# A change to a kernel

A Trainium2 kernel in Tile for eight cores. Each change is traced through the code before it is run; then its result is given, and at the end why.

## The inputs

From the reference program:

~~~python
kernel_name = 'mk_seq_postln_d1_jaxref_r8_c61703'
_drawn_inputs = setup_float32
def setup_float32(seed: int=0):
    np.random.seed(seed)
    _w = jnp.asarray
    def _L0_attn_setup():
        import jax, jax.numpy as jnp
        import numpy as np
        D_MODEL = 256
        N_HEADS = 16
        HEAD_DIM = D_MODEL // N_HEADS
        ROPE_THETA = 10000.0
        BATCH = 2
        SEQ_LEN = 256
        def _apply_rope(x):
            S = x.shape[2]
            inv_freq = 1.0 / ROPE_THETA ** (jnp.arange(0, HEAD_DIM, 2, dtype=jnp.float32) / HEAD_DIM)
            t = jnp.arange(S, dtype=jnp.float32)
            freqs = jnp.outer(t, inv_freq)
            cos = jnp.cos(freqs)
            sin = jnp.sin(freqs)
            x1 = x[..., 0::2]
            x2 = x[..., 1::2]
            rot = jnp.stack([x1 * cos - x2 * sin, x1 * sin + x2 * cos], axis=-1)
            return rot.reshape(x.shape)
        key = jax.random.key(0)
        ks = jax.random.split(key, 5)
        scale = 1.0 / np.sqrt(D_MODEL)
        x = jax.random.normal(ks[0], (BATCH, SEQ_LEN, D_MODEL), dtype=jnp.float32)
        Wq = jax.random.normal(ks[1], (D_MODEL, D_MODEL), dtype=jnp.float32) * scale
        Wk = jax.random.normal(ks[2], (D_MODEL, D_MODEL), dtype=jnp.float32) * scale
        Wv = jax.random.normal(ks[3], (D_MODEL, D_MODEL), dtype=jnp.float32) * scale
        Wo = jax.random.normal(ks[4], (D_MODEL, D_MODEL), dtype=jnp.float32) * scale
        return {'x': x, 'Wq': Wq, 'Wk': Wk, 'Wv': Wv, 'Wo': Wo}
    _L0_attn_in = _L0_attn_setup()
    def _L0_ffn_setup():
        import jax, jax.numpy as jnp
        import numpy as np
        def _sparsify_2to4(h):
            B, S, I = h.shape
            g = h.reshape(B, S, I // 4, 4)
            a = jnp.abs(g)
            _, idx = jax.lax.top_k(a, 2)
            pos = jnp.arange(4)
            mask = (pos == idx[..., 0:1]) | (pos == idx[..., 1:2])
            return (g * mask.astype(g.dtype)).reshape(B, S, I)
        key = jax.random.key(0)
        k1, k2, k3, k4 = jax.random.split(key, 4)
        B, S, H, I = (4, 256, 256, 1024)
        x = jax.random.normal(k1, (B, S, H), dtype=jnp.float32)
        w_gate = jax.random.normal(k2, (H, I), dtype=jnp.float32) / np.sqrt(H)
        w_up = jax.random.normal(k3, (H, I), dtype=jnp.float32) / np.sqrt(H)
        w_down = jax.random.normal(k4, (I, H), dtype=jnp.float32) / np.sqrt(I)
        return {'x': x, 'w_gate': w_gate, 'w_up': w_up, 'w_down': w_down}
    _L0_ffn_in = _L0_ffn_setup()
    _d = {'L0_attn_x': _L0_attn_in['x'], 'L0_attn_Wq': _L0_attn_in['Wq'], 'L0_attn_Wk': _L0_attn_in['Wk'], 'L0_attn_Wv': _L0_attn_in['Wv'], 'L0_attn_Wo': _L0_attn_in['Wo'], 'L0_ffn_w_gate': _L0_ffn_in['w_gate'], 'L0_ffn_w_up': _L0_ffn_in['w_up'], 'L0_ffn_w_down': _L0_ffn_in['w_down']}
    _x0 = _d['L0_attn_x']
    _d['L0_attn_x'] = jax.random.normal(jax.random.fold_in(jax.random.key(0), 1), (8, 512, 256), dtype=_x0.dtype)
    del _x0
    return _d
def setup_float32(seed=0):
    import zlib
    import numpy as np
    out = dict(_drawn_inputs(seed))
    spreads = {}
    factors = {}
    for name, (base, spread) in spreads.items():
        noise = np.random.default_rng([zlib.crc32(name.encode()), seed]).standard_normal(out[name].shape)
        drawn = base * np.exp(spread * noise) if base else spread * noise
        out[name] = jnp.asarray(drawn.astype(out[name].dtype))
    for name, factor in factors.items():
        out[name] = (out[name] * factor).astype(out[name].dtype)
    return out
def setup_inputs():
    return {k: jnp.asarray(v).astype(jnp.bfloat16) for k, v in setup_float32(0).items()}
~~~

## The kernel

This version passes the check below.

~~~python
import ml_dtypes
import numpy as np
import concourse.bass as bass
from concourse import mybir
from concourse.libnrt import CoreAddress, get_dma_mask_from_physical, logical_to_physical_core_id
BF = mybir.dt.bfloat16
F32 = mybir.dt.float32
ALU = mybir.AluOpType
ACT = mybir.ActivationFunctionType
S, D, NH, HD, I = 512, 256, 16, 16, 1024
NB = 4
def input_shard_spec():
    return {"L0_attn_x": (("core_a", "core_b", "hbm"), None, None)}
def _tables():
    inv = 1.0 / 10000.0 ** (np.arange(0, HD, 2, dtype=np.float64) / HD)
    ang = np.arange(S, dtype=np.float64)[None, :] * inv[:, None]
    cos = np.repeat(np.cos(ang), 2, axis=0)
    sin = np.repeat(np.sin(ang), 2, axis=0)
    rope = np.tile(np.concatenate([cos, sin], 0), (4, 1))
    d = np.zeros((32, 32))
    for j in range(8):
        e, o = 2 * j, 2 * j + 1
        ke = [(e, 1.0), (16 + o, -1.0)]
        ko = [(16 + e, 1.0), (o, 1.0)]
        for src, v in ke:
            d[src, e] += v
            d[src, 16 + o] -= v
        for src, v in ko:
            d[src, o] += v
            d[src, 16 + e] += v
    dd = np.zeros((128, 128))
    for h in range(4):
        dd[32 * h : 32 * h + 32, 32 * h : 32 * h + 32] = d
    return np.concatenate([np.eye(128), dd, rope], 1).astype(ml_dtypes.bfloat16)
def kernel(tc, ins, outs):
    nc = tc.nc
    x, out = ins["L0_attn_x"], outs[0]
    P = 128
    import contextlib
    with contextlib.ExitStack() as st:
        cst = st.enter_context(tc.sbuf_pool(name="cst", bufs=1))
        wk = st.enter_context(tc.sbuf_pool(name="wk", bufs=4))
        pp = st.enter_context(tc.sbuf_pool(name="pp", bufs=1))
        pS = st.enter_context(tc.psum_pool(name="pS", bufs=2))
        pG = st.enter_context(tc.psum_pool(name="pG", bufs=1))
        tab = nc.inline_tensor(_tables(), name="tabs")
        consts = cst.tile([P, 768], BF, name="consts")
        ident, dmat, rope = consts[:, 0:128], consts[:, 128:256], consts[:, 256:768]
        xs = cst.tile([P, NB, D], BF, name="xs")
        wq = cst.tile([P, 2, D], BF, name="wq")
        wkk = cst.tile([P, 2, D], BF, name="wkk")
        wv = cst.tile([P, 2, D], BF, name="wv")
        wo = cst.tile([P, 2, D], BF, name="wo")
        wg = cst.tile([P, 2, I], BF, name="wg")
        wu = cst.tile([P, 2, I], BF, name="wu")
        wd = cst.tile([P, 2, 4, D], BF, name="wd")
        def rows(nm):
            return ins["L0_" + nm][:, :].rearrange("(b p) d -> p b d", p=P)
        nc.sync.dma_start(consts[:, 0:256], tab[:, 0:256])
        nc.scalar.dma_start(xs[:], x[0].rearrange("(b p) d -> p b d", p=P))
        nc.sync.dma_start(wkk[:], rows("attn_Wk"))
        nc.scalar.dma_start(wq[:], rows("attn_Wq"))
        nc.sync.dma_start(consts[:, 256:768], tab[:, 256:768])
        nc.sync.dma_start(wv[:], rows("attn_Wv"))
        nc.sync.dma_start(wo[:], rows("attn_Wo"))
        nc.sync.dma_start(wg[:], rows("ffn_w_gate"))
        nc.sync.dma_start(wu[:], rows("ffn_w_up"))
        nc.sync.dma_start(wd[:], ins["L0_ffn_w_down"][:, :].rearrange("(a j r) h -> j a r h", j=P, r=4))
        vaug = cst.tile([P, NB, NH, HD + 1], BF, name="vaug")
        qm = cst.tile([P, 4, 4, S], BF, name="qm")
        U32 = mybir.dt.uint32
        nc.vector.memset(qm[:, :, :, 0:P].bitcast(U32), 0)
        nc.vector.memset(qm[:, :, :, P:S].bitcast(U32), 0)
        nc.gpsimd.memset(vaug[:, :, :, HD : HD + 1], 1.0)
        kd = cst.tile([P, 4, S], BF, name="kd")
        mhalf = cst.tile([P, 1], F32, name="mhalf")
        nc.gpsimd.memset(mhalf[:], -0.5)
        xT = cst.tile([P, 2, S], BF, name="xT")
        wqT = cst.tile([P, 2, 2 * D], BF, name="wqT")
        wkT = cst.tile([P, 2, 2 * D], BF, name="wkT")
        wvT = cst.tile([P, 2, D], BF, name="wvT")
        woT = cst.tile([P, 2, D], BF, name="woT")
        def copy(eng, o, i):
            if eng is nc.scalar:
                eng.copy(o, i)
            else:
                eng.tensor_copy(o, i)
        def transpose_w(dst, src, blks, eng):
            n = len(blks)
            ps = pS.tile([P, 2, n * P], BF, name="tps", tag="s")
            for k, b in enumerate(blks):
                for ib in range(2):
                    nc.tensor.transpose(ps[:, ib, k * P : (k + 1) * P], src[:, b, ib * P : (ib + 1) * P], ident)
            if dst.shape[2] == 2 * n * P:
                for ib in range(2):
                    o4 = dst[:, ib].rearrange("p (h t r) -> p h t r", t=2, r=HD)
                    i4 = ps[:, ib].rearrange("p (h r) -> p h r", r=HD).unsqueeze(2).to_broadcast([P, NH, 2, HD])
                    copy(nc.scalar if ib else nc.vector, o4, i4)
            else:
                copy(eng, dst, ps[:])
        transpose_w(xT[:, :, 0:P], xs, [0], nc.vector)
        transpose_w(wkT, wkk, [0, 1], None)
        transpose_w(wqT, wq, [0, 1], None)
        ropeb = rope.rearrange("p (b q) -> p b q", b=NB)
        def proj0():
            sl = slice(0, P)
            rp = ropeb[:, 0:1, :].to_broadcast([P, 4, P])
            kps = pS.tile([P, 4, P], F32, name="kps", tag="s")
            for g in range(4):
                for ib in range(2):
                    nc.tensor.matmul(kps[:, g, :], wkT[:, ib, g * P : (g + 1) * P], xT[:, ib, sl], start=ib == 0, stop=ib == 1)
            kx = wk.tile([P, 4, P], BF, name="kx")
            nc.vector.tensor_mul(kx[:], kps[:], rp)
            qps = pS.tile([P, 4, P], F32, name="qps", tag="s")
            for g in range(4):
                for ib in range(2):
                    nc.tensor.matmul(qps[:, g, :], wqT[:, ib, g * P : (g + 1) * P], xT[:, ib, sl], start=ib == 0, stop=ib == 1)
            kps2 = pS.tile([P, 4, P], F32, name="kps2", tag="s")
            nc.tensor.matmul(kps2[:], dmat, kx[:], start=True, stop=True)
            nc.scalar.copy(kd[:, :, sl], kps2[:])
            qx = wk.tile([P, 4, P], BF, name="qx")
            nc.vector.tensor_mul(qx[:], qps[:], rp)
            for hl in range(4):
                r = slice(32 * hl, 32 * hl + 32)
                nc.vector.tensor_copy(qm[r, :, hl, sl], qx[r, :, :])
        R = S - P
        qxr = cst.tile([P, 4, R], BF, name="qxr")
        def proj_rest(gp):
            gs = slice(2 * gp, 2 * gp + 2)
            rp = rope[:, P:S].unsqueeze(1).to_broadcast([P, 2, R])
            kps = pS.tile([P, 2, S], F32, name="kps", tag="s")
            for t in range(2):
                g = 2 * gp + t
                for ib in range(2):
                    nc.tensor.matmul(kps[:, t, 0:R], wkT[:, ib, g * P : (g + 1) * P], xT[:, ib, P:S], start=ib == 0, stop=ib == 1)
            kx = wk.tile([P, 2, R], BF, name="kxr")
            nc.vector.tensor_mul(kx[:], kps[:, :, 0:R], rp)
            qps = pS.tile([P, 2, S], F32, name="qps", tag="s")
            for t in range(2):
                g = 2 * gp + t
                for ib in range(2):
                    nc.tensor.matmul(qps[:, t, 0:R], wqT[:, ib, g * P : (g + 1) * P], xT[:, ib, P:S], start=ib == 0, stop=ib == 1)
            kps2 = pS.tile([P, 2, S], F32, name="kps2", tag="s")
            for t in range(2):
                nc.tensor.matmul(kps2[:, t, 0:R], dmat, kx[:, t], start=True, stop=True)
            nc.scalar.copy(kd[:, gs, P:S], kps2[:, :, 0:R])
            nc.vector.tensor_mul(qxr[:, gs], qps[:, :, 0:R], rp)
            for hl in range(4):
                r = slice(32 * hl, 32 * hl + 32)
                nc.sync.dma_start(qm[r, gs, hl, P:S], qxr[r, gs, :])
        def vproj(blk):
            sl = slice(blk * P, (blk + 1) * P)
            vps = pS.tile([P, D], F32, name="vps", tag="s")
            for ib in range(2):
                nc.tensor.matmul(vps[:], xT[:, ib, sl], wvT[:, ib, :], start=ib == 0, stop=ib == 1)
            nc.scalar.copy(vaug[:, blk, :, 0:HD], vps[:].rearrange("p (h r) -> p h r", h=NH))
        own = pp.tile([P, NB, D], BF, name="own")
        gat = pp.tile([P, NB, 8, D], BF, name="gat")
        def layernorm(ps, dst, tg):
            zb = wk.tile([P, D], BF, name="zb" + tg)
            stt = wk.tile([P, 6], F32, name="stt" + tg)
            mv = wk.tile([P, 2], F32, name="mv" + tg)
            rs = wk.tile([P, 1], F32, name="rs" + tg)
            ve = wk.tile([P, 1], F32, name="ve" + tg)
            nc.scalar.copy(zb[:], ps)
            nc.vector.bn_stats(stt[:], zb[:])
            nc.vector.bn_aggr(mv[:], stt[:])
            nc.vector.tensor_scalar_add(ve[:], mv[:, 1:2], 1e-5)
            nc.gpsimd.tensor_tensor(rs[:], ve[:], mhalf[:], ALU.pow)
            nc.vector.tensor_scalar(dst, zb[:], mv[:, 0:1], rs[:], ALU.subtract, ALU.mult)
        x1s, mids = {}, {}
        def attention(i):
            o = pG.tile([P, NH, HD + 1], F32, name="o", tag="o")
            sl = slice(i * P, (i + 1) * P)
            pairs = [(g, kb) for g in range(4) for kb in range(i + 1)]
            pts = {}
            for n in range(0, len(pairs), 2):
                two = pairs[n : n + 2]
                sp = pS.tile([P, 2, 4, P], F32, name="sp", tag="s")
                for t, (g, kb) in enumerate(two):
                    nc.tensor.matmul(sp[:, t], kd[:, g, kb * P : (kb + 1) * P], qm[:, g, :, sl], start=True, stop=True)
                pt = wk.tile([P, 2, 4, P], BF, name="pt", bufs=12)
                nc.scalar.activation(pt[:], sp[:], ACT.Exp, scale=0.25)
                for t, (g, kb) in enumerate(two):
                    if kb == i:
                        nc.gpsimd.affine_select(
                            out=pt[:, t], in_=pt[:, t], pattern=[[0, 4], [1, P]], compare_op=ALU.is_ge,
                            fill=0.0, base=0, channel_multiplier=-1,
                        )
                    pts[g, kb] = pt[:, t]
                for g, kb in two:
                    if kb == i:
                        for hl in range(4):
                            h = 4 * g + hl
                            for k2 in range(i + 1):
                                nc.tensor.matmul(o[:, h], pts[g, k2][:, hl], vaug[:, k2, h], start=k2 == 0, stop=k2 == i)
                yield
            rec = wk.tile([P, NH, 1], F32, name="rec")
            nc.vector.reciprocal(rec[:], o[:, :, HD : HD + 1])
            at = wk.tile([P, D], BF, name="at")
            nc.vector.tensor_mul(at[:].rearrange("p (h r) -> p h r", h=NH), o[:, :, 0:HD], rec[:].to_broadcast([P, NH, HD]))
            tp = pG.tile([P, 2, P], BF, name="tp", tag="o")
            for b in range(2):
                nc.tensor.transpose(tp[:, b], at[:, b * P : (b + 1) * P], ident)
            aT = wk.tile([P, 2, P], BF, name="aT")
            nc.vector.tensor_copy(aT[:], tp[:])
            z = pG.tile([P, D], F32, name="z", tag="o")
            for b in range(2):
                nc.tensor.matmul(z[:], aT[:, b], woT[:, b], start=b == 0, stop=False)
            for b in range(2):
                nc.tensor.matmul(z[:, b * P : (b + 1) * P], xT[:, b, sl], ident, start=False, stop=b == 1)
            x1 = wk.tile([P, D], BF, name="x1")
            layernorm(z[:], x1[:], "a")
            x1s[i] = x1
            yield
        def ffn(i):
            x1 = x1s[i]
            tp = pG.tile([P, 2, P], BF, name="tp2", tag="o")
            for b in range(2):
                nc.tensor.transpose(tp[:, b], x1[:, b * P : (b + 1) * P], ident)
            x1T = wk.tile([P, 2, P], BF, name="x1T")
            nc.vector.tensor_copy(x1T[:], tp[:])
            yield
            h = wk.tile([P, 2, 4, P], BF, name="h")
            for jb in range(2):
                gps = pG.tile([P, 4, P], F32, name="gps", tag="g")
                ups = pG.tile([P, 4, P], F32, name="ups", tag="u")
                for ps, w in ((gps, wg), (ups, wu)):
                    for r in range(4):
                        for b in range(2):
                            lhs = w[:, b, jb * 512 + r : (jb + 1) * 512 : 4]
                            nc.tensor.matmul(ps[:, r], lhs, x1T[:, b], start=b == 0, stop=b == 1)
                th = wk.tile([P, 4, P], BF, name="th")
                nc.scalar.activation(th[:], gps[:], ACT.Tanh, scale=0.5)
                t1 = wk.tile([P, 4, P], BF, name="t1")
                nc.vector.scalar_tensor_tensor(t1[:], th[:], 1.0, gps[:], ALU.add, ALU.mult)
                nc.vector.scalar_tensor_tensor(h[:, jb], t1[:], 0.5, ups[:], ALU.mult, ALU.mult)
                yield
            a = wk.tile([P, 2, 4, P], BF, name="a")
            c = wk.tile([P, 2, 2, P], BF, name="c")
            mm = wk.tile([P, 2, 4, P], BF, name="mm")
            wl = wk.tile([P, 2, 4, P], BF, name="wl")
            dd = wk.tile([P, 2, 1, P], BF, name="dd")
            e = wk.tile([P, 2, 2, P], BF, name="e")
            kp = wk.tile([P, 2, 4, P], BF, name="kp")
            hk = wk.tile([P, 2, 4, P], BF, name="hk")
            U16 = mybir.dt.uint16
            V = nc.vector
            V.tensor_single_scalar(a[:].bitcast(U16), h[:].bitcast(U16), 0x7FFF, ALU.bitwise_and)
            ev, od = a[:, :, 0::2], a[:, :, 1::2]
            V.tensor_tensor(mm[:, :, 0::3], ev, od, ALU.max)
            V.tensor_tensor(mm[:, :, 1:3], ev, od, ALU.min)
            V.tensor_tensor(c[:], ev, od, ALU.is_ge)
            V.tensor_tensor(wl[:, :, 0:2], mm[:, :, 0:2], mm[:, :, 2:4], ALU.is_ge)
            V.tensor_scalar(wl[:, :, 2:4], wl[:, :, 0:2], -1.0, 1.0, ALU.mult, ALU.add)
            V.tensor_sub(dd[:], wl[:, :, 0:1], wl[:, :, 1:2])
            V.tensor_mul(e[:], c[:], dd[:].to_broadcast([P, 2, 2, P]))
            V.tensor_add(kp[:, :, 0::2], wl[:, :, 1:3], e[:])
            V.tensor_sub(kp[:, :, 1::2], wl[:, :, 0::3], e[:])
            for jb in range(2):
                V.tensor_mul(hk[:, jb], kp[:, jb], h[:, jb])
            mids[i] = x1T, hk
            yield
        def down(i):
            x1T, hk = mids[i]
            z = pG.tile([P, D], F32, name="z2", tag="t")
            for jb in range(2):
                for r in range(4):
                    nc.tensor.matmul(z[:], hk[:, jb, r], wd[:, jb, r], start=jb + r == 0, stop=False)
            for b in range(2):
                nc.tensor.matmul(z[:, b * P : (b + 1) * P], x1T[:, b], ident, start=False, stop=b == 1)
            layernorm(z[:], own[:, i], "f")
        def ship(n, blks):
            lo, hi = blks[0], blks[-1] + 1
            nc.sync.dma_start(out[0, lo * P : hi * P, :].rearrange("(b p) d -> p b d", p=P), own[:, lo:hi])
            recv = cc.sems[n]
            for arm in tc.SwitchCoreId([mybir.EngineType.Pool, mybir.EngineType.SP], n=128):
                rank = arm.logical % 8
                base = arm.logical - rank
                if rank:
                    peer = logical_to_physical_core_id(base, arm.node_id_4)
                    ca = CoreAddress.from_physical(peer)
                    mask = get_dma_mask_from_physical(arm.pa.phys, peer)
                    for b in blks:
                        cc.remote_dma(gat[:, b, rank], own[:, b], remote_sem=recv, pid=ca.pnc, routing_id=ca.rid, dma_engine_mask=mask)
                else:
                    if n == 0:
                        cc.wait_entry_barrier(synchronizes=[gat[:]])
                    inc = 0
                    for r in range(1, 8):
                        m = get_dma_mask_from_physical(logical_to_physical_core_id(base + r, arm.node_id_4), arm.pa.phys)
                        inc += bin(m).count("1") * len(blks)
                    cc.wait_inc(recv, inc, acquire=[gat[:, lo:hi]])
                    for b in blks:
                        nc.sync.dma_start(out[1:8, b * P : (b + 1) * P, :].rearrange("r p d -> p r d"), gat[:, b, 1:8])
        proj0()
        transpose_w(wvT[:], wv, [0, 1], nc.scalar)
        vproj(0)
        transpose_w(xT[:, :, P:S], xs, [1, 2, 3], nc.vector)
        with tc.collective(replica_groups=[list(range(8))], shared_outs=[gat[:]], sems=2) as cc:
            transpose_w(woT[:], wo, [0, 1], nc.vector)
            def go(gen, n=1):
                for _ in range(n):
                    next(gen, None)
            A = [attention(i) for i in range(NB)]
            F = [ffn(i) for i in range(NB)]
            go(A[0], 2)
            proj_rest(0)
            go(A[0], 9)
            proj_rest(1)
            for b in range(1, NB):
                vproj(b)
            for i in range(1, NB):
                n = 2 * (i + 1)
                go(F[i - 1], 1)
                go(A[i], 2)
                go(F[i - 1], 1)
                go(A[i], 1)
                go(F[i - 1], 1)
                go(A[i], 1)
                go(F[i - 1], 1)
                go(A[i], (n - 4) // 2)
                down(i - 1)
                go(A[i], 20)
            go(F[NB - 1], 9)
            ship(0, [0, 1, 2])
            down(NB - 1)
            ship(1, [3])
~~~

## The check

Each version is built for the chip and then run in the instruction-level simulator with its race detector on. The run must end, and the outputs must be finite and agree with the reference within bounds. A version can fail by a data race, a semaphore race, a deadlock, NaN or inf, wrong values, a read of memory that it has not written, or a refusal by the build. The simulator fills memory that was never written with NaN and refuses most reads of bytes that still belong to an earlier tile. Tile gives a tile its slot at its first write; tiles of one tag take their slots in the order in which the code first writes them, while other ready work may be reordered; a deadlock over slots is found when the kernel is built.

## Change 1, to the kernel above

~~~diff
--- before.py
+++ after.py
@@ -56,12 +56,18 @@
         wd = cst.tile([P, 2, 4, D], BF, name="wd")
         def rows(nm):
             return ins["L0_" + nm][:, :].rearrange("(b p) d -> p b d", p=P)
-        nc.sync.dma_start(consts[:, 0:256], tab[:, 0:256])
-        nc.scalar.dma_start(xs[:], x[0].rearrange("(b p) d -> p b d", p=P))
+        warm = cst.tile([P, S], BF, name="warm")
+        nc.vector.memset(warm[:].bitcast(mybir.dt.uint32), 0)
+        wps = pG.tile([P, S], F32, name="wps", tag="t")
+        for k in range(9):
+            nc.tensor.matmul(wps[:], warm[:, 0:P], warm[:], start=True, stop=True)
+        nc.sync.dma_start(xs[:, 0], x[0, 0:P, :])
+        nc.scalar.dma_start(consts[:, 0:256], tab[:, 0:256])
         nc.sync.dma_start(wkk[:], rows("attn_Wk"))
         nc.scalar.dma_start(wq[:], rows("attn_Wq"))
         nc.sync.dma_start(consts[:, 256:768], tab[:, 256:768])
         nc.sync.dma_start(wv[:], rows("attn_Wv"))
+        nc.sync.dma_start(xs[:, 1:4], x[0, P:S, :].rearrange("(b p) d -> p b d", p=P))
         nc.sync.dma_start(wo[:], rows("attn_Wo"))
         nc.sync.dma_start(wg[:], rows("ffn_w_gate"))
         nc.sync.dma_start(wu[:], rows("ffn_w_up"))
@@ -70,7 +76,7 @@
         qm = cst.tile([P, 4, 4, S], BF, name="qm")
         U32 = mybir.dt.uint32
         nc.vector.memset(qm[:, :, :, 0:P].bitcast(U32), 0)
-        nc.vector.memset(qm[:, :, :, P:S].bitcast(U32), 0)
+        nc.gpsimd.memset(qm[:, :, :, P:S].bitcast(U32), 0)
         nc.gpsimd.memset(vaug[:, :, :, HD : HD + 1], 1.0)
         kd = cst.tile([P, 4, S], BF, name="kd")
         mhalf = cst.tile([P, 1], F32, name="mhalf")
@@ -87,7 +93,7 @@
                 eng.tensor_copy(o, i)
         def transpose_w(dst, src, blks, eng):
             n = len(blks)
-            ps = pS.tile([P, 2, n * P], BF, name="tps", tag="s")
+            ps = pS.tile([P, 2, 1024], BF, name="tps", tag="s")[:, :, 0 : n * P]
             for k, b in enumerate(blks):
                 for ib in range(2):
                     nc.tensor.transpose(ps[:, ib, k * P : (k + 1) * P], src[:, b, ib * P : (ib + 1) * P], ident)
@@ -97,7 +103,7 @@
                     i4 = ps[:, ib].rearrange("p (h r) -> p h r", r=HD).unsqueeze(2).to_broadcast([P, NH, 2, HD])
                     copy(nc.scalar if ib else nc.vector, o4, i4)
             else:
-                copy(eng, dst, ps[:])
+                copy(eng, dst, ps)
         transpose_w(xT[:, :, 0:P], xs, [0], nc.vector)
         transpose_w(wkT, wkk, [0, 1], None)
         transpose_w(wqT, wq, [0, 1], None)
@@ -170,12 +176,12 @@
             nc.vector.tensor_scalar(dst, zb[:], mv[:, 0:1], rs[:], ALU.subtract, ALU.mult)
         x1s, mids = {}, {}
         def attention(i):
-            o = pG.tile([P, NH, HD + 1], F32, name="o", tag="o")
             sl = slice(i * P, (i + 1) * P)
             pairs = [(g, kb) for g in range(4) for kb in range(i + 1)]
+            twos = [pairs[n : n + 2] for n in range(0, len(pairs), 2)]
+            lag = 2 if i == 0 else 1
             pts = {}
-            for n in range(0, len(pairs), 2):
-                two = pairs[n : n + 2]
+            def scores(two):
                 sp = pS.tile([P, 2, 4, P], F32, name="sp", tag="s")
                 for t, (g, kb) in enumerate(two):
                     nc.tensor.matmul(sp[:, t], kd[:, g, kb * P : (kb + 1) * P], qm[:, g, :, sl], start=True, stop=True)
@@ -188,13 +194,22 @@
                             fill=0.0, base=0, channel_multiplier=-1,
                         )
                     pts[g, kb] = pt[:, t]
+            def pv(two):
                 for g, kb in two:
                     if kb == i:
                         for hl in range(4):
                             h = 4 * g + hl
                             for k2 in range(i + 1):
                                 nc.tensor.matmul(o[:, h], pts[g, k2][:, hl], vaug[:, k2, h], start=k2 == 0, stop=k2 == i)
-                yield
+            for n in range(len(twos) + lag):
+                if n < len(twos):
+                    scores(twos[n])
+                    yield
+                if n >= lag:
+                    if n == lag:
+                        o = pG.tile([P, NH, HD + 1], F32, name="o", tag="o")
+                    pv(twos[n - lag])
+                    yield
             rec = wk.tile([P, NH, 1], F32, name="rec")
             nc.vector.reciprocal(rec[:], o[:, :, HD : HD + 1])
             at = wk.tile([P, D], BF, name="at")
@@ -293,35 +308,36 @@
                     cc.wait_inc(recv, inc, acquire=[gat[:, lo:hi]])
                     for b in blks:
                         nc.sync.dma_start(out[1:8, b * P : (b + 1) * P, :].rearrange("r p d -> p r d"), gat[:, b, 1:8])
+        def go(gen, n=1):
+            for _ in range(n):
+                next(gen, None)
+        A = [attention(i) for i in range(NB)]
+        F = [ffn(i) for i in range(NB)]
         proj0()
+        go(A[0], 2)
         transpose_w(wvT[:], wv, [0, 1], nc.scalar)
         vproj(0)
-        transpose_w(xT[:, :, P:S], xs, [1, 2, 3], nc.vector)
+        go(A[0], 2)
+        transpose_w(woT[:], wo, [0, 1], nc.vector)
+        go(A[0], 9)
+        transpose_w(xT[:, :, P:S], xs, [1, 2, 3], nc.scalar)
         with tc.collective(replica_groups=[list(range(8))], shared_outs=[gat[:]], sems=2) as cc:
-            transpose_w(woT[:], wo, [0, 1], nc.vector)
-            def go(gen, n=1):
-                for _ in range(n):
-                    next(gen, None)
-            A = [attention(i) for i in range(NB)]
-            F = [ffn(i) for i in range(NB)]
-            go(A[0], 2)
             proj_rest(0)
-            go(A[0], 9)
             proj_rest(1)
             for b in range(1, NB):
                 vproj(b)
             for i in range(1, NB):
-                n = 2 * (i + 1)
+                n = 4 * (i + 1)
+                go(F[i - 1], 1)
+                go(A[i], 4)
                 go(F[i - 1], 1)
                 go(A[i], 2)
                 go(F[i - 1], 1)
-                go(A[i], 1)
+                go(A[i], 2)
                 go(F[i - 1], 1)
-                go(A[i], 1)
-                go(F[i - 1], 1)
-                go(A[i], (n - 4) // 2)
+                go(A[i], (n - 8) // 2)
                 down(i - 1)
-                go(A[i], 20)
+                go(A[i], 40)
             go(F[NB - 1], 9)
             ship(0, [0, 1, 2])
             down(NB - 1)
~~~

### Trace

1. Hunks, in order.
 - Warm-up: new SBUF tile `warm` [128,512] BF, new PSUM tile `wps` [128,512] F32 under pG tag "t", and nine matmuls. The load of `xs` is split into block 0 and blocks 1..3; `consts[:, 0:256]` moves to the scalar queue.
 - The memset of `qm[:, :, :, P:S]` moves from VectorE to GpSimd.
 - `tps` becomes [128,2,1024] BF, sliced to `n * P` columns, tag "s". The `else` copy takes `ps` instead of `ps[:]`.
 - `attention`: `scores` and `pv` are split with a lag; `o` is created later; there are more yields.
 - Driver: attention 0 moves ahead of the collective, `woT` and the `xT` remainder are reordered, and the trip counts change.

2. Space. In PSUM, tag "s" has its largest tile at 2*4*128*4 = 4096 B, two banks, times 2 bufs = 4 banks. The new `tps` is 2*1024*2 = 4096 B, so the maximum is unchanged. In pG, tags o, g, u, t take one bank each; `wps` is 512*4 = 2048 B, exactly one bank, where `z2` of 1024 B was padded to one already. Total 4+4 = 8 banks, which fits. SBUF grows by 1024 B for `warm`; the largest items are `pt` 24576, `qm` 16384 and `gat` 16384, and the total stays under about 208 KiB.

3. Warm-up matmuls. `nc.vector.memset(warm[:].bitcast(mybir.dt.uint32), 0)` covers 256 words, all 1024 bytes, before the first read. The stationary operand is [128,128] and the moving operand [128,512], with a 512-column fp32 output, the limit of one bank in the Trainium skill's PSUM page. Each has `start=True`, so nothing accumulates. Does the unread `wps` keep slot "t" for ever? Its release depends on its accessors, which are the nine matmuls alone; `z2` in `down(0)` is the next tile of that tag and its first matmul starts with `start=jb + r == 0`. The slot frees, and stale written bits are cleared.

4. Loads. `xs[:, 0]` is [128,256] and matches `x[0, 0:P, :]`. `xs[:, 1:4]` is [128,3,256]; rows 128..511 give b = 3, p = 128, so block b+1 receives the right rows. The readers are `transpose_w(xT[:, :, 0:P], xs, [0], ...)`, block 0, and the later `[1, 2, 3]`. Each byte has a writer earlier in code, and Tile's dependencies make the reader wait. `ident` and `dmat` come from the scalar-queue DMA, `rope` from the sync one; together they still cover columns 0..767.

5. The `qm` memset. Start column 128 in BF is byte 256, and 384 columns become 192 words, so the view is legal. GpSimd writes SBUF, not PSUM. Could it land after the DMA `qm[r, gs, hl, P:S]`? The memset precedes it in code and overlaps it, so Tile adds the write-after-write wait. The VectorE half, 0:P, shares no bytes. Off-diagonal zeros therefore exist before any score reads them.

6. `tps`. The `ib` stride is 1024 BF = 2048 B, so half 0 lies in the first bank and half 1 in the second. No transpose crosses a bank: the widest is k = 2, columns 256..383. The outputs are unit-step runs of even length on 4-byte starts, the case where the Trainium skill's PSUM page says each transposed element lands at its own address. The copy reads only 0:n*P, all of it written by transposes. Branch test: `wkT` and `wqT` have shape[2] = 512 = 2*2*128, the duplicate path; `wvT` 256, `xT` 128 and 384 take the other. `ps` is now an access pattern, which serves both `ps[:, ib]` and `copy(eng, dst, ps)`. ScalarE reads bf16 PSUM for the remainder, an allowed read.

7. Attention 0. Pairs: (0,0),(1,0),(2,0),(3,0); `twos` has 2 entries; lag 2. Trips: n=0 scores 0, yield; n=1 scores 1, yield; n=2 `o` created, pv 0, yield; n=3 pv 1, yield; then the tail and a yield. The driver's `go(A[0], 2)` after `proj0()` does both scores, needing `kd` and `qm` columns 0:128, written in `proj0`. Then `wvT` and `vproj(0)` write `vaug[:, 0]`; column 16 comes from the ones memset. The second `go(A[0], 2)` does pv. `woT` is written next, and `go(A[0], 9)` runs the tail reading `woT` and `xT[:, b, 0:128]`. No read precedes its write in code.
 Does `pv` see `o`? It is a closure variable assigned at n == lag, before the first `pv` call.

8. Attention 1..3, lag 1. For i=1: `twos` = 4, yields = 4 scores + 4 pv = 8, and `n = 4 * (i + 1)` = 8. The driver takes 4+2+2+0, then 40 for the tail. For i=2: 6 entries, 12 yields, 4+2+2+2 = 10, the rest by 40. For i=3: 8 entries, 16 yields, 4+2+2+4 = 12, the rest by 40.
 Middle trip, i=2: `twos[0]` = (0,0),(0,1) has no kb == 2, so pv 0 issues nothing; `twos[1]` = (0,2),(1,0) triggers g=0 with k2 = 0,1,2, all scored by then. Every group 0..3 meets its (g,i) once. The last pass, n = len(twos), issues pv of the last entry. All 16 heads are written before `rec` reads `o`.

9. Slots of tag "o" (one buffer). Order of first writes in code: o0, tp0, z0, tp2 of F[0], o1, tp1, z1, tp2 of F[1], and so on. Does the later `o` slip past another user? F uses "o" only in its first step, which precedes `go(A[i], 4)`; its other steps use g and u, and `down` uses t. Each predecessor's readers (`x1T` copy, `rec`, `at`, `aT`, `zb`) do not need the successor. No cycle.

10. Slots of tag "s" (two). Sequence: three tps, kps, qps, kps2, sp0, sp1, tps(wv), vps, tps(wo), tps(x rest), kps. kps2 reuses the slot of kps after `kx` reads it; sp0 waits for `qx`; sp1 waits for the `kd` copy; tps(wv) waits for exp 0. Each release comes from work earlier in code. With lag 1, scores n+1 waits only for exp n-1, which needs no pv unless `pt` is exhausted: `pt` has 12 buffers, a group of i=3 spans 2 tiles plus one of lag, and older ones have had their pv. No deadlock.

11. Accumulation in `o`'s bank. Sixteen heads share a bank, and `start=k2 == 0` clears the bits of that whole bank. An interleaving of two open heads would lose a sum. The code finishes k2 = 0..i for a head before the next head's start, and the lag means `pts` are more often ready when issued, so stalls inside a head are rarer. The scores between pv calls go to pS banks. The sequence as written is safe.

12. FFN and ship. F needs 4 resumes to set `mids[i]`; the driver gives four before `down(i - 1)`. x1s[0] exists before F[0] starts, since `go(A[0], 9)` finishes A[0]. `own` is written by `down(0..2)` before `ship(0, ...)` and by `down(3)` before `ship(1, ...)`. The semaphore lines are untouched, and the entry barrier and the remote DMAs stay inside `tc.collective`.

13. Weighing. No fault follows from the printed lines. The riskiest new access is the delayed `pv` writing `o` under tag "o" amid other users; it closes by F's only tag-"o" tile preceding `go(A[i], 4)`, and by `pv(twos[n - lag])` visiting every entry. Small doubt remains over instruction reordering inside the bank of `o`. The forecast is a pass.

Verdict before the run: it passes the check (chance of passing: 88 in 100).

### Result

The version passed the check.

## Why change 1 passed

A near version read memory that it had not written, or went out of bounds:

~~~text
concourse.bass_interp.WorkerFailure: Worker process crashed during simulation: 1 (exit code 1), 2 (exit code 1), 3 (exit code 1), 4 (exit code 1), 5 (exit code 1), 6 (exit code 1), 7 (exit code 1), 8 (exit code 1)
Worker 1 raised RuntimeError: Attempt to read data for sbuf tensor vaug_141 (id: 16) accessed memory that's partially uninitialized
(The other workers' errors are in this exception's `raised`, and on stderr.)
~~~

From that version to this one (the hunks that bear on the fault; one other is left out):

~~~diff
--- before.py
+++ after.py
@@ -177,10 +177,10 @@
         x1s, mids = {}, {}
         def attention(i):
-            o = pG.tile([P, NH, HD + 1], F32, name="o", tag="o")
             sl = slice(i * P, (i + 1) * P)
             pairs = [(g, kb) for g in range(4) for kb in range(i + 1)]
+            twos = [pairs[n : n + 2] for n in range(0, len(pairs), 2)]
+            lag = 2 if i == 0 else 1
             pts = {}
-            for n in range(0, len(pairs), 2):
-                two = pairs[n : n + 2]
+            def scores(two):
                 sp = pS.tile([P, 2, 4, P], F32, name="sp", tag="s")
                 for t, (g, kb) in enumerate(two):
@@ -188,5 +188,4 @@
                 pt = wk.tile([P, 2, 4, P], BF, name="pt", bufs=12)
                 nc.scalar.activation(pt[:], sp[:], ACT.Exp, scale=0.25)
-                yield
                 for t, (g, kb) in enumerate(two):
                     if kb == i:
@@ -196,5 +195,5 @@
                         )
                     pts[g, kb] = pt[:, t]
-                yield
+            def pv(two):
                 for g, kb in two:
                     if kb == i:
@@ -203,5 +202,13 @@
                             for k2 in range(i + 1):
                                 nc.tensor.matmul(o[:, h], pts[g, k2][:, hl], vaug[:, k2, h], start=k2 == 0, stop=k2 == i)
-                yield
+            for n in range(len(twos) + lag):
+                if n < len(twos):
+                    scores(twos[n])
+                    yield
+                if n >= lag:
+                    if n == lag:
+                        o = pG.tile([P, NH, HD + 1], F32, name="o", tag="o")
+                    pv(twos[n - lag])
+                    yield
             rec = wk.tile([P, NH, 1], F32, name="rec")
             nc.vector.reciprocal(rec[:], o[:, :, HD : HD + 1])
@@ -308,5 +315,5 @@
         F = [ffn(i) for i in range(NB)]
         proj0()
-        go(A[0], 5)
+        go(A[0], 2)
         transpose_w(wvT[:], wv, [0, 1], nc.scalar)
         vproj(0)
~~~

Moving attention 0 ahead of the `wvT` transpose and `vproj(0)` is where the near version broke. The `pv` matmuls read `vaug[:, k2, h]`, all 17 columns; `nc.gpsimd.memset(vaug[:, :, :, HD : HD + 1], 1.0)` fills only the last, and `vproj(0)` fills the other 16.

Tile derives dependencies from the order in which the code writes instructions, so a read traced before its write has no producer to wait for.

Here `lag = 2 if i == 0 else 1` makes the first two resumes of `A[0]` score groups only, and `go(A[0], 2)` after `proj0()` stops there. `vproj(0)` is traced next, and the second `go(A[0], 2)` issues both `pv` calls.

The near version had three yields per `two`, a pair of groups (after the exp, after the select, after the matmuls) and called `go(A[0], 5)` first. Its third resume issued the matmuls of the first two groups before `vproj(0)`. The message names `vaug_141` as "partially uninitialized", which fits the ones column being written and the rest not. It does not name the instruction, but no printed instruction other than these matmuls reads `vaug`. The rule comes from the code's order and the check's refusal of unwritten reads.

On a chip. No chip run of this version is shown, and a pass in the simulator leaves that open.

The trace in hindsight. Step 7 decided it: it counted the resumes of attention 0 and placed `vproj(0)` between the scores and the matmuls that read `vaug`. Step 13 named tag "o" as the riskiest access, though the near version broke on `vaug`; step 7 had already closed that. In step 11 the remark that `pts` are "more often ready" is a guess about timing, and nothing rests on it. The pass settles, for the simulator only, the doubt about reordering inside the bank of `o`.

To carry over. When a generator-driven kernel moves a consumer ahead of its producer, count the resumes and check that no resume traced before the producer issues the read; a tile with one column preset is still unwritten elsewhere.
